# Splitting the first image's opening channel sums between the Scalar and Vector engines, and moving the second image's sums one step later

A Trainium2 kernel in raw Bass, reviewed for correctness before it was run.

## The reference

~~~python
import numpy as np
import jax
import jax.numpy as jnp
def _softmax(x, axis=-1):
    return jax.nn.softmax(x, axis=axis)
def _gelu(x):
    return jax.nn.gelu(x, approximate=True)
def _silu(x):
    return jax.nn.silu(x)
def _sigmoid(x):
    return jax.nn.sigmoid(x)
def _layernorm(x, axis=-1, eps=1e-5):
    m = jnp.mean(x, axis=axis, keepdims=True)
    v = jnp.var(x, axis=axis, keepdims=True)
    return (x - m) / jnp.sqrt(v + eps)
def _scatter_add(tgt, idx, src, axis=0):
    return tgt.at[idx].add(src)
def _segment_sum(src, seg, n):
    return jax.ops.segment_sum(src, seg, n)
kernel_name = 'mk_conv_preact_d4_conv_nchw16_536d5a'
def setup_inputs(seed: int = 0):
    np.random.seed(seed)
    _w = jnp.asarray
    def _rec_inputs():
        import jax
        import jax.numpy as jnp
        _gk = jax.random.key(seed)
        x = -9.26e-05 + 0.9999 * jax.random.normal(jax.random.fold_in(_gk, 1), (16, 16, 384, 384), jnp.float32)
        return x
    x = _rec_inputs()
    def _L0_conv_setup():
        import jax, jax.numpy as jnp
        import numpy as np
        B, CIN, COUT, K, H, W_SP = (16, 16, 16, 3, 384, 384)
        key = jax.random.key(seed)
        k1, k2 = jax.random.split(key)
        x = jax.random.normal(k1, (B, CIN, H, W_SP), dtype=jnp.float32)
        W = jax.random.normal(k2, (COUT, CIN, K, K), dtype=jnp.float32) * 0.05
        return {'x': x, 'W': W}
    _L0_conv_all = _L0_conv_setup()
    _L0_conv_in = {k: v for k, v in _L0_conv_all.items() if k in ('W', )}
    del _L0_conv_all
    def _L1_conv_setup():
        import jax, jax.numpy as jnp
        import numpy as np
        B, CIN, COUT, K, H, W_SP = (16, 16, 16, 3, 384, 384)
        key = jax.random.key(seed)
        k1, k2 = jax.random.split(key)
        x = jax.random.normal(k1, (B, CIN, H, W_SP), dtype=jnp.float32)
        W = jax.random.normal(k2, (COUT, CIN, K, K), dtype=jnp.float32) * 0.05
        return {'x': x, 'W': W}
    _L1_conv_all = _L1_conv_setup()
    _L1_conv_in = {k: v for k, v in _L1_conv_all.items() if k in ('W', )}
    del _L1_conv_all
    def _L2_conv_setup():
        import jax, jax.numpy as jnp
        import numpy as np
        B, CIN, COUT, K, H, W_SP = (16, 16, 16, 3, 384, 384)
        key = jax.random.key(seed)
        k1, k2 = jax.random.split(key)
        x = jax.random.normal(k1, (B, CIN, H, W_SP), dtype=jnp.float32)
        W = jax.random.normal(k2, (COUT, CIN, K, K), dtype=jnp.float32) * 0.05
        return {'x': x, 'W': W}
    _L2_conv_all = _L2_conv_setup()
    _L2_conv_in = {k: v for k, v in _L2_conv_all.items() if k in ('W', )}
    del _L2_conv_all
    def _L3_conv_setup():
        import jax, jax.numpy as jnp
        import numpy as np
        B, CIN, COUT, K, H, W_SP = (16, 16, 16, 3, 384, 384)
        key = jax.random.key(seed)
        k1, k2 = jax.random.split(key)
        x = jax.random.normal(k1, (B, CIN, H, W_SP), dtype=jnp.float32)
        W = jax.random.normal(k2, (COUT, CIN, K, K), dtype=jnp.float32) * 0.05
        return {'x': x, 'W': W}
    _L3_conv_all = _L3_conv_setup()
    _L3_conv_in = {k: v for k, v in _L3_conv_all.items() if k in ('W', )}
    del _L3_conv_all
    return {
        "x": x,
        "L0_conv_W": _L0_conv_in["W"],
        "L1_conv_W": _L1_conv_in["W"],
        "L2_conv_W": _L2_conv_in["W"],
        "L3_conv_W": _L3_conv_in["W"],
    }
def reference(x, L0_conv_W, L1_conv_W, L2_conv_W, L3_conv_W):
    import jax
    import jax.numpy as jnp
    def _L0_conv_ref(x, W):
        import jax, jax.numpy as jnp
        import numpy as np
        B, CIN, COUT, K, H, W_SP = (16, 16, 16, 3, 384, 384)
        b, cin, h, w = x.shape
        cout, _, kh, kw = W.shape
        mask = (x >= 0).astype(x.dtype)
        att = mask.reshape(b, cin, kh, h // kh, kw, w // kw).mean(axis=(3, 5))
        att = att.reshape(b, cin, kh * kw)
        att = kh * kw * jax.nn.softmax(att, axis=2) - 1.0
        att = 1.0 + jax.nn.sigmoid(att).reshape(b, cin, kh, kw)
        wmod = W[None, :, :, :, :] * att[:, None, :, :, :]
        def conv_one(xi, wi):
            return jax.lax.conv_general_dilated(xi[None], wi, window_strides=(1, 1), padding=[(1, 1), (1, 1)], dimension_numbers=('NCHW', 'OIHW', 'NCHW'))[0]
        y = jax.vmap(conv_one)(x, wmod)
        return y
    def _L1_conv_ref(x, W):
        import jax, jax.numpy as jnp
        import numpy as np
        B, CIN, COUT, K, H, W_SP = (16, 16, 16, 3, 384, 384)
        b, cin, h, w = x.shape
        cout, _, kh, kw = W.shape
        mask = (x >= 0).astype(x.dtype)
        att = mask.reshape(b, cin, kh, h // kh, kw, w // kw).mean(axis=(3, 5))
        att = att.reshape(b, cin, kh * kw)
        att = kh * kw * jax.nn.softmax(att, axis=2) - 1.0
        att = 1.0 + jax.nn.sigmoid(att).reshape(b, cin, kh, kw)
        wmod = W[None, :, :, :, :] * att[:, None, :, :, :]
        def conv_one(xi, wi):
            return jax.lax.conv_general_dilated(xi[None], wi, window_strides=(1, 1), padding=[(1, 1), (1, 1)], dimension_numbers=('NCHW', 'OIHW', 'NCHW'))[0]
        y = jax.vmap(conv_one)(x, wmod)
        return y
    def _L2_conv_ref(x, W):
        import jax, jax.numpy as jnp
        import numpy as np
        B, CIN, COUT, K, H, W_SP = (16, 16, 16, 3, 384, 384)
        b, cin, h, w = x.shape
        cout, _, kh, kw = W.shape
        mask = (x >= 0).astype(x.dtype)
        att = mask.reshape(b, cin, kh, h // kh, kw, w // kw).mean(axis=(3, 5))
        att = att.reshape(b, cin, kh * kw)
        att = kh * kw * jax.nn.softmax(att, axis=2) - 1.0
        att = 1.0 + jax.nn.sigmoid(att).reshape(b, cin, kh, kw)
        wmod = W[None, :, :, :, :] * att[:, None, :, :, :]
        def conv_one(xi, wi):
            return jax.lax.conv_general_dilated(xi[None], wi, window_strides=(1, 1), padding=[(1, 1), (1, 1)], dimension_numbers=('NCHW', 'OIHW', 'NCHW'))[0]
        y = jax.vmap(conv_one)(x, wmod)
        return y
    def _L3_conv_ref(x, W):
        import jax, jax.numpy as jnp
        import numpy as np
        B, CIN, COUT, K, H, W_SP = (16, 16, 16, 3, 384, 384)
        b, cin, h, w = x.shape
        cout, _, kh, kw = W.shape
        mask = (x >= 0).astype(x.dtype)
        att = mask.reshape(b, cin, kh, h // kh, kw, w // kw).mean(axis=(3, 5))
        att = att.reshape(b, cin, kh * kw)
        att = kh * kw * jax.nn.softmax(att, axis=2) - 1.0
        att = 1.0 + jax.nn.sigmoid(att).reshape(b, cin, kh, kw)
        wmod = W[None, :, :, :, :] * att[:, None, :, :, :]
        def conv_one(xi, wi):
            return jax.lax.conv_general_dilated(xi[None], wi, window_strides=(1, 1), padding=[(1, 1), (1, 1)], dimension_numbers=('NCHW', 'OIHW', 'NCHW'))[0]
        y = jax.vmap(conv_one)(x, wmod)
        return y
    def _gn(v, G=8, eps=1e-5):
        B_, C_, H_, W_ = v.shape
        g = v.reshape(B_, G, C_ // G, H_, W_)
        m = jnp.mean(g, axis=(2, 3, 4), keepdims=True)
        s = jnp.var(g, axis=(2, 3, 4), keepdims=True)
        return ((g - m) / jnp.sqrt(s + eps)).reshape(v.shape)
    def _ln_c(v, eps=1e-6):
        m = jnp.mean(v, axis=1, keepdims=True)
        s = jnp.var(v, axis=1, keepdims=True)
        return (v - m) / jnp.sqrt(s + eps)
    def _ln_t(v, eps=1e-5):
        m = jnp.mean(v, axis=-1, keepdims=True)
        s = jnp.var(v, axis=-1, keepdims=True)
        return (v - m) / jnp.sqrt(s + eps)
    def _to_tokens(v):
        B_, C_, H_, W_ = v.shape
        return v.reshape(B_, C_, H_ * W_).transpose(0, 2, 1)
    def _from_tokens(t, like):
        B_, C_, H_, W_ = like.shape
        return t.transpose(0, 2, 1).reshape(B_, C_, H_, W_)
    x = x + _L0_conv_ref(_gn(x), L0_conv_W)
    x = x + _L1_conv_ref(_gn(x), L1_conv_W)
    x = x + _L2_conv_ref(_gn(x), L2_conv_W)
    x = x + _L3_conv_ref(_gn(x), L3_conv_W)
    return x
_drawn_inputs = setup_inputs
def setup_inputs(seed=0):
    import zlib
    import numpy as np
    out = dict(_drawn_inputs(seed))
    spreads = {}
    factors = {}
    for name, (base, spread) in spreads.items():
        noise = np.random.default_rng([zlib.crc32(name.encode()), seed]).standard_normal(out[name].shape)
        drawn = base * np.exp(spread * noise) if base else spread * noise
        out[name] = jnp.asarray(drawn.astype(out[name].dtype))
    for name, factor in factors.items():
        out[name] = (out[name] * factor).astype(out[name].dtype)
    return out
~~~

## The kernel before

This version passed the check below.

~~~python
from contextlib import ExitStack
import concourse.bass as bass
from concourse import mybir
F32 = mybir.dt.float32
F16 = mybir.dt.float16
BF16 = mybir.dt.bfloat16
U8 = mybir.dt.uint8
ALU = mybir.AluOpType
ACT = mybir.ActivationFunctionType
AX = mybir.AxisListType
P = 128
B, C, H, W = 16, 16, 384, 384
L = 4
KK = 3
BR = P // C
NB = H // BR
CB = 3
NC = NB // CB
CH = CB * W
RING = 8
CELLS = RING * CB
ROWS = (0, 7, 1, 2, 3, 4, 5, 6)
GROUPS = ((0, 4), (4, 9), (9, 13), (13, 16))
WP = W + 2
HS = BR * C * KK
GROUP = 2
GN = GROUP * H * W
AN = (H // KK) * (W // KK)
NR = KK * KK
EPS = 1e-5
WSCALE = 64.0
SMALL = 384
NMASK = KK * BR
CONSTS = 2 * P + NMASK + 2
MEAN_INCS = 2
PREP_INCS = 10
SCALE_INCS = 2
SPREAD_INCS = 5
WEIGHT_INCS = 4
MODULATIONS = 2
QUAD = RING // 2
PAIR = 2
FIRST_DMAS, SECOND_DMAS, QUAD_DMAS = 6, 4, 6
HALF_DMAS = (SECOND_DMAS + QUAD_DMAS, 2 * QUAD_DMAS)
GROUP_DMAS = BR
class Schedule:
    def __init__(self, mean_after, stats_after, counts, variances, splits, sends):
        self.mean_after = mean_after
        self.stats_after = stats_after
        self.counts = counts
        self.variances = variances
        self.splits = splits
        self.sends = sends
EARLY = {0: [6, 7], 1: [8, 9], **{i: [i + RING] for i in range(2, NC - RING)}}
RESIDENT = Schedule(
    0, 10,
    {i: [i] for i in range(NR)},
    {2: [0, 1], 3: [2, 3], 4: [4, 5], 5: [6, 7], 6: [8, 9], 7: [10], 8: [11, 12, 13], 9: [14, 15]},
    {**EARLY, 11: [16, 17], 12: [18, 19], 13: [20], 14: [21]},
    {0: [(4, QUAD)], 3: [(8, QUAD)], 7: [(12, QUAD)], 12: [(16, PAIR)], 13: [(18, PAIR)]},
)
ARRIVING = Schedule(
    4, 12,
    {4: [0], 5: [1], 6: [2], 7: [3], 8: [4], 9: [5], 10: [6], 11: [7, 8]},
    {5: [0, 1], 6: [2, 3], 7: [4, 5], 8: [6, 7, 8], 9: [9, 10, 11], 10: [12, 13], 11: [14, 15]},
    {**EARLY, 13: [16, 17], 14: [18, 19], 15: [20, 21]},
    {0: [(4, QUAD)], 3: [(8, QUAD)], 7: [(12, QUAD)], 14: [(16, PAIR), (18, PAIR)]},
)
SPLIT_AHEAD = 6
STORES = {4: [0], 9: [1], 13: [2], 16: [3]}
LOADS = {6: [0], 11: [1], 15: [2], 17: [3]}
LAST_SUMS = {16: [9, 10], 17: [11, 12], 19: [13, 14, 15]}
SUMS = ({9: [0, 1, 2, 3], 15: [4, 5, 6, 7, 8], **LAST_SUMS},
        {9: [0, 1, 2, 3], 11: [4, 5, 6], 15: [7, 8], **LAST_SUMS})
def build(nc, x_in, dense_in, border_in, const_in, out):
    with ExitStack() as ctx:
        def sb(name, shape, dt):
            return ctx.enter_context(nc.sbuf_tensor(name, shape, dt))
        def sem(name):
            return ctx.enter_context(nc.semaphore(name))
        img = [sb(f"image{p}", [P, NC * CH], F32) for p in range(2)]
        split = sb("split", [P, 2, CELLS, WP], F16)
        halo = sb("halo", [96, CELLS, WP], F16)
        normed = [sb(f"normed{i}", [P, CH], F32) for i in range(2)]
        wdense = [sb(f"wdense{p}", [P, 2, HS], F16) for p in range(2)]
        wborder = [sb(f"wborder{p}", [96, KK * 2 * C], F16) for p in range(2)]
        dense = sb("dense", [P, HS], F32)
        border = sb("border", [96, KK * 2 * C], F32)
        const = sb("const", [P, CONSTS], F32)
        zeros = sb("zeros", [32, WP], F16)
        over = sb("over", [P, NB // KK * (W // KK)], U8)
        dump = [sb(f"dump{i}", [P, CH], BF16) for i in range(2)]
        sums = [sb(f"sums{p}", [P, NC], F32) for p in range(2)]
        squares = sb("squares", [P, NC], F32)
        counts = sb("counts", [P, NR], F32)
        mean = sb("mean", [P, 1], F32)
        negmean = sb("negmean", [P, 1], F32)
        stats = sb("stats", [P, NC + NR], F32)
        var = sb("var", [P, 1], F32)
        vareps = sb("vareps", [P, 1], F32)
        scale = [sb(f"scale{p}", [P, 1], F32) for p in range(2)]
        shift = [sb(f"shift{p}", [P, 1], F32) for p in range(2)]
        top = sb("top", [P, 1], F32)
        att = [sb(f"att{i}", [P, NR], F32) for i in range(6)]
        esum = sb("esum", [P, 1], F32)
        erec = sb("erec", [P, 1], F32)
        spread = [sb(f"spread{i}", [P, KK, BR], F32) for i in range(3)]
        ps = ctx.enter_context(nc.psum_tensor("ps", [P, 2, CB + 1, 512], F32))
        group_m = const[:, 0:P]
        channel_m = const[:, P:2 * P]
        mask = const[:, 2 * P:2 * P + NMASK].rearrange("p (k r) -> p k r", k=KK)
        neghalf = const[:, 2 * P + NMASK:2 * P + NMASK + 1]
        one = const[:, 2 * P + NMASK + 1:2 * P + NMASK + 2]
        const_loaded = sem("const_loaded")
        zeroed = sem("zeroed")
        loaded = [[sem(f"loaded{p}_{g}") for g in range(len(GROUPS))] for p in range(2)]
        stored = [[sem(f"stored{p}_{g}") for g in range(len(GROUPS))] for p in range(2)]
        fresh_summed = sem("fresh_summed")
        conv_done = sem("conv_done")
        banks_free = sem("banks_free")
        normed_done = sem("normed_done")
        high_done = sem("high_done")
        low_done = sem("low_done")
        halo_done = [sem(f"halo_done{i}") for i in range(RING // QUAD)]
        halo_first = sem("halo_first")
        border_added = sem("border_added")
        mean_psum = sem("mean_psum")
        mean_ready = sem("mean_ready")
        counted = sem("counted")
        squared = sem("squared")
        stats_psum = sem("stats_psum")
        prep = sem("prep")
        scale_ready = sem("scale_ready")
        exps = sem("exps")
        spreaded = sem("spreaded")
        dense_loaded = sem("dense_loaded")
        modulated = sem("modulated")
        weights_ready = sem("weights_ready")
        def chunk(p, c):
            return img[p][:, c * CH:(c + 1) * CH]
        def by_row(ap):
            return ap.rearrange("p (b w) -> p b w", w=W)
        def ring_rows(part, slot):
            return split[:, part, slot * CB:(slot + 1) * CB, 1:1 + W]
        block = ctx.enter_context(nc.Block())
        @block.sync
        def _(sp):
            def transfer(p, g, image, store):
                first, end = GROUPS[g]
                tensor = out if store else x_in
                for slot in reversed(range(BR)):
                    row = first * CB * BR + ROWS[slot]
                    last = row + ((end - first) * CB - 1) * BR
                    dram = tensor[bass.ds(image, 1), :, row:last + 1:BR, :].rearrange("i c b w -> (i c) b w")
                    lane = 32 * (slot // 2) + slot % 2
                    sram = img[p][lane:lane + 2 * C - 1:2, first * CH:end * CH].rearrange("c (b w) -> c b w", w=W)
                    if store:
                        sp.dma_start(dram, sram).then_inc(stored[p][g], 16)
                    else:
                        sp.dma_start(sram, dram).then_inc(loaded[p][g], 16)
            def store(p, g, pair, k):
                sp.wait_ge(banks_free, NC * k + GROUPS[g][1] + 2)
                transfer(p, g, 2 * pair + p, True)
            def load(p, g, pair):
                sp.wait_ge(stored[p][g], 16 * GROUP_DMAS * pair)
                transfer(p, g, 2 * pair + p, False)
            def to_halo(done, side, to, n, both, high):
                cells = slice(to, to + n)
                sp.dma_start(halo[32 * side:32 * side + 32, cells, :], both).then_inc(done, 16)
                sp.dma_start(halo[64 + side:64 + side + 2 * C - 1:2, cells, :], high).then_inc(done, 16)
            def send(done, slot, t, n, side):
                at = slot * CB + t
                to = (at + 1 if side == 0 else at - 1) % CELLS
                lanes = slice(1 - side, 2 * C - side, 2)
                to_halo(done, side, to, n, split[lanes, :, at:at + n, :], split[lanes, 0, at:at + n, :])
            def send_zeros(done, side, to):
                to_halo(done, side, to, 1, zeros[:, :].unsqueeze(1), zeros[0:C, :].unsqueeze(1))
            def send_borders(c, n, number, slot_used):
                slot = c % RING
                done = halo_first if c == 0 else halo_done[slot // QUAD]
                sp.wait_ge(high_done, number + n)
                sp.wait_ge(low_done, number + n)
                if slot == 0:
                    if c == 0:
                        send_zeros(done, 0, 0)
                    else:
                        send(done, slot, 0, 1, 1)
                    send(done, slot, 1, n * CB - 1, 1)
                else:
                    send(done, slot, 0, n * CB, 1)
                if slot_used is not None:
                    sp.wait_ge(conv_done, slot_used)
                if slot + n < RING:
                    send(done, slot, 0, n * CB, 0)
                else:
                    send(done, slot, 0, n * CB - 1, 0)
                    if c + n == NC:
                        send_zeros(done, 1, CELLS - 1)
                    else:
                        send(done, slot, n * CB - 1, 1, 0)
            def load_weights(layer, k):
                sp.wait_ge(weights_ready, WEIGHT_INCS * (k + 1))
                sp.dma_start(dense[:, :], dense_in[bass.ds(layer, 1), :, :].rearrange("l p n -> (l p) n")).then_inc(dense_loaded, 16)
                sp.dma_start(border[:, :], border_in[bass.ds(layer, 1), :, :].rearrange("l p n -> (l p) n")).then_inc(dense_loaded, 16)
            def phase(sch, k, layer_after, jobs):
                for i in range(NC):
                    if i == 3:
                        load_weights(layer_after, k)
                    for job, p, g, pair, ago in jobs.get(i, []):
                        if job == "store":
                            store(p, g, pair, k - ago)
                    for q, n in sch.sends.get(i, []):
                        send_borders(q % NC, n, NC * k + q, NC * k + q + n - RING + 1)
                    for job, p, g, pair, ago in jobs.get(i, []):
                        if job == "load":
                            load(p, g, pair)
            sp.dma_start(const[:, :], const_in).then_inc(const_loaded, 16)
            sp.dma_start(dense[:, :], dense_in[0]).then_inc(dense_loaded, 16)
            sp.dma_start(border[:, :], border_in[0]).then_inc(dense_loaded, 16)
            for g in range(len(GROUPS)):
                transfer(0, g, 0, False)
            for g in range(len(GROUPS)):
                transfer(1, g, 1, False)
            sp.wait_ge(zeroed, 3)
            send_borders(0, PAIR, 0, None)
            send_borders(PAIR, PAIR, PAIR, None)
            def jobs_of(p, pair, more, base):
                jobs = {}
                for i in range(base, base + NC):
                    jobs[i - base] = ([("load", p, g, pair + 1, base // NC) for g in LOADS.get(i, []) if more]
                                      + [("store", p, g, pair, base // NC) for g in STORES.get(i, [])])
                return jobs
            def both(a, b):
                return {i: a.get(i, []) + b.get(i, []) for i in range(NC)}
            def head(pair, previous):
                phase(ARRIVING, 8 * pair, 0, jobs_of(1, pair - 1, True, NC) if previous else {})
                phase(RESIDENT, 8 * pair + 1, 1, {})
            def middle(pair):
                with sp.Fori(1, L - 1) as layer:
                    phase(RESIDENT, 8 * pair + 2 * layer, layer, {})
                    phase(RESIDENT, 8 * pair + 2 * layer + 1, layer + 1, {})
            def tail(pair, more):
                phase(RESIDENT, 8 * pair + 6, L - 1, jobs_of(0, pair, more, 0))
                phase(ARRIVING, 8 * pair + 7, 0, both(jobs_of(0, pair, more, NC), jobs_of(1, pair, more, 0)))
            head(0, False)
            middle(0)
            with sp.Fori(1, B // 2) as pair:
                tail(pair - 1, True)
                head(pair, True)
                middle(pair)
            tail(B // 2 - 1, False)
            for g in STORES[NC]:
                store(1, g, B // 2 - 1, L * B - 1)
            for p in range(2):
                for g in range(len(GROUPS)):
                    sp.wait_ge(stored[p][g], 16 * GROUP_DMAS * (B // 2))
        @block.scalar
        def _(act):
            def fresh(p, c, pair):
                g = [first <= c < end for first, end in GROUPS].index(True)
                act.wait_ge(loaded[p][g], 16 * GROUP_DMAS * (pair + 1))
                before = NC * (2 * pair + p) + c
                if not isinstance(before, int) or before:
                    act.wait_ge(fresh_summed, before)
                nc.scalar.activation(dump[1][:, :], chunk(p, c), ACT.Identity,
                                     accum_out=sums[p][:, c:c + 1]).then_inc(fresh_summed, 1)
            def square(p, c, n):
                act.wait_ge(mean_ready, MEAN_INCS * (n + 1))
                before = NC * n + c
                if not isinstance(before, int) or before:
                    act.wait_ge(squared, before)
                nc.scalar.activation(dump[0][:, :], chunk(p, c), ACT.Square, bias=negmean[:, :],
                                     accum_out=squares[:, c:c + 1]).then_inc(squared, 1)
            def slot_free(k, q):
                if q < RING:
                    return banks_free, NC * k + q - RING + 3
                return conv_done, NC * k + q - RING + 1
            def normalise(p, c, number, free=None):
                if free is not None:
                    act.wait_ge(*free)
                if not isinstance(number, int) or number >= 2:
                    act.wait_ge(low_done, number - 1)
                nc.scalar.activation(normed[c % 2][:, :], chunk(p, c), ACT.Identity, bias=shift[p][:, :],
                                     scale=scale[p][:, :]).then_inc(normed_done, 1)
                nc.scalar.activation(ring_rows(0, c % RING), by_row(chunk(p, c)), ACT.Identity, bias=shift[p][:, :],
                                     scale=scale[p][:, :]).then_inc(high_done, 1)
            def exp_shares(n):
                act.wait_ge(prep, PREP_INCS * n + 5)
                nc.scalar.activation(att[1][:, :], att[0][:, :], ACT.Exp, accum_out=esum[:, :]).then_inc(exps, 1)
            def exp_sigmoid(n):
                act.wait_ge(prep, PREP_INCS * n + 7)
                nc.scalar.activation(att[3][:, :], att[2][:, :], ACT.Exp, bias=one, scale=-float(NR)).then_inc(exps, 1)
            def phase(sch, p, k, sums_due):
                n = k + 1
                for i in range(NC):
                    if i == sch.stats_after:
                        exp_shares(n)
                        exp_sigmoid(n)
                        act.wait_ge(scale_ready, SCALE_INCS * (n + 1))
                    for q in sch.splits.get(i, []):
                        normalise(p if q < NC else 1 - p, q % NC, NC * k + q, slot_free(k, q))
                    for c in sch.variances.get(i, []):
                        square(1 - p, c, n)
                    for fp, c, pair in sums_due.get(i, []):
                        fresh(fp, c, pair)
            act.wait_ge(const_loaded, 16)
            for c in range(NC):
                fresh(0, c, 0)
            for c in range(NC):
                square(0, c, 0)
            exp_shares(0)
            exp_sigmoid(0)
            act.wait_ge(scale_ready, SCALE_INCS)
            act.wait_ge(zeroed, 3)
            for q in range(SPLIT_AHEAD):
                normalise(0, q, q)
            def sums_of(p, pair, base):
                return {i - base: [(p, c, pair + 1) for c in SUMS[p].get(i, [])] for i in range(base, base + NC)}
            def both(a, b):
                return {i: a.get(i, []) + b.get(i, []) for i in range(NC)}
            def head(pair, due):
                phase(ARRIVING, 0, 8 * pair, due)
                phase(RESIDENT, 1, 8 * pair + 1, {})
            def middle(pair):
                with act.Fori(1, L - 1) as layer:
                    phase(RESIDENT, 0, 8 * pair + 2 * layer, {})
                    phase(RESIDENT, 1, 8 * pair + 2 * layer + 1, {})
            head(0, {i: [(1, c, 0) for c in range(4 * i, 4 * i + 4)] for i in range(4)})
            middle(0)
            with act.Fori(1, B // 2) as pair:
                phase(RESIDENT, 0, 8 * pair - 2, sums_of(0, pair - 1, 0))
                phase(ARRIVING, 1, 8 * pair - 1, both(sums_of(0, pair - 1, NC), sums_of(1, pair - 1, 0)))
                head(pair, sums_of(1, pair - 1, NC))
                middle(pair)
            phase(RESIDENT, 0, 4 * B - 2, {})
            act.sem_inc(fresh_summed, NC)
            phase(ARRIVING, 1, 4 * B - 1, {})
        @block.vector
        def _(dve):
            def evacuate(p, c, number):
                dve.wait_ge(conv_done, number + 1)
                for t in range(CB):
                    rows = img[p][0:32, c * CH + t * W:c * CH + (t + 1) * W]
                    nc.vector.scalar_tensor_tensor(
                        out=rows, in0=ps[32 * t:32 * t + 32, c % 2, CB, 0:W], scalar=1.0 / WSCALE, in1=rows,
                        op0=ALU.mult, op1=ALU.add).then_inc(border_added, 1)
                dve.wait_ge(border_added, CB * (number + 1))
                nc.vector.scalar_tensor_tensor(
                    out=by_row(chunk(p, c)), in0=ps[:, c % 2, 0:CB, 0:W], scalar=1.0 / WSCALE, in1=by_row(chunk(p, c)),
                    op0=ALU.mult, op1=ALU.add, accum_out=sums[p][:, c:c + 1]).then_inc(banks_free, 1)
            def take_mean(n, half):
                dve.wait_ge(mean_psum, n + 1)
                nc.vector.tensor_reduce(mean[:, :], ps[:, half, CB, SMALL:SMALL + NC], AX.X, ALU.add).then_inc(mean_ready, 1)
                dve.wait_ge(mean_ready, MEAN_INCS * n + 1)
                nc.vector.tensor_scalar(negmean[:, :], mean[:, :], -1.0, None, ALU.mult).then_inc(mean_ready, 1)
            def count(p, r, n):
                v, h = divmod(r, KK)
                nb, w = NB // KK, W // KK
                dve.wait_ge(counted, NR * n + r)
                region = img[p][:, v * nb * W:(v + 1) * nb * W].rearrange("p (b w) -> p b w", w=W)[:, :, h * w:(h + 1) * w]
                nc.vector.tensor_scalar(over[:, :].rearrange("p (b w) -> p b w", w=w), region, mean[:, :], None,
                                        ALU.is_ge, ALU.add, accum_out=counts[:, r:r + 1]).then_inc(counted, 1)
            def take_stats(n, half):
                dve.wait_ge(stats_psum, n + 1)
                nc.vector.tensor_copy(stats[:, :], ps[:, half, CB, SMALL:SMALL + NC + NR]).then_inc(prep, 1)
                dve.wait_ge(prep, PREP_INCS * n + 1)
                nc.vector.tensor_reduce(var[:, :], stats[:, 0:NC], AX.X, ALU.add).then_inc(prep, 1)
                nc.vector.tensor_reduce(top[:, :], stats[:, NC:NC + NR], AX.X, ALU.max).then_inc(prep, 1)
                dve.wait_ge(prep, PREP_INCS * n + 3)
                nc.vector.tensor_scalar(vareps[:, :], var[:, :], EPS, None, ALU.add).then_inc(prep, 1)
                nc.vector.tensor_scalar(att[0][:, :], stats[:, NC:NC + NR], top[:, :], None, ALU.subtract).then_inc(prep, 1)
            def attention(n):
                dve.wait_ge(exps, 2 * n + 1)
                nc.vector.reciprocal(erec[:, :], esum[:, :]).then_inc(prep, 1)
                dve.wait_ge(prep, PREP_INCS * n + 6)
                nc.vector.tensor_scalar(att[2][:, :], att[1][:, :], erec[:, :], None, ALU.mult).then_inc(prep, 1)
                dve.wait_ge(exps, 2 * n + 2)
                nc.vector.tensor_scalar(att[4][:, :], att[3][:, :], 1.0, None, ALU.add).then_inc(prep, 1)
                dve.wait_ge(prep, PREP_INCS * n + 8)
                nc.vector.reciprocal(att[1][:, :], att[4][:, :]).then_inc(prep, 1)
                dve.wait_ge(prep, PREP_INCS * n + 9)
                nc.vector.tensor_scalar(att[5][:, :], att[1][:, :], WSCALE, WSCALE, ALU.mult, ALU.add).then_inc(prep, 1)
            def low(c, number):
                dve.wait_ge(normed_done, number + 1)
                dve.wait_ge(high_done, number + 1)
                if c == 0 and not isinstance(number, int):
                    dve.wait_ge(low_done, number)
                nc.vector.tensor_tensor(ring_rows(1, c % RING), by_row(normed[c % 2][:, :]), ring_rows(0, c % RING),
                                        ALU.subtract).then_inc(low_done, 1)
            def phase(sch, p, k):
                n = k + 1
                for i in range(NC):
                    evacuate(p, i, NC * k + i)
                    if i == sch.mean_after:
                        take_mean(n, (i + 1) % 2)
                        dve.wait_ge(mean_ready, MEAN_INCS * (n + 1))
                    if i == sch.stats_after:
                        take_stats(n, (i + 1) % 2)
                        attention(n)
                    for r in sch.counts.get(i, []):
                        count(1 - p, r, n)
                    for q in sch.splits.get(i, []):
                        if q >= NC:
                            low(q - NC, NC * k + q)
            nc.vector.memset(split[:, :, :, :], 0.0).then_inc(zeroed, 1)
            nc.vector.memset(halo[:, :, :], 0.0).then_inc(zeroed, 1)
            nc.vector.memset(zeros[:, :], 0.0).then_inc(zeroed, 1)
            dve.sem_inc(banks_free, 2)
            take_mean(0, 0)
            dve.wait_ge(mean_ready, MEAN_INCS)
            for r in range(NR):
                count(0, r, 0)
            take_stats(0, 0)
            attention(0)
            for q in range(SPLIT_AHEAD):
                low(q, q)
            with dve.Fori(0, B // 2) as pair:
                phase(ARRIVING, 0, 8 * pair)
                phase(RESIDENT, 1, 8 * pair + 1)
                with dve.Fori(1, L - 1) as layer:
                    phase(RESIDENT, 0, 8 * pair + 2 * layer)
                    phase(RESIDENT, 1, 8 * pair + 2 * layer + 1)
                phase(RESIDENT, 0, 8 * pair + 6)
                phase(ARRIVING, 1, 8 * pair + 7)
        @block.gpsimd
        def _(pool):
            def spread_attention(n):
                shape = [P, KK, BR]
                value = att[5][:, :].rearrange("p (k x) -> p k x", k=KK)
                base = SPREAD_INCS * n
                pool.wait_ge(prep, PREP_INCS * (n + 1))
                for ky in range(KK):
                    nc.gpsimd.tensor_tensor(spread[ky][:, :, :], mask[:, ky, :].unsqueeze(1).to_broadcast(shape),
                                            value[:, ky, :].unsqueeze(2).to_broadcast(shape), ALU.mult).then_inc(spreaded, 1)
                pool.wait_ge(spreaded, base + 3)
                nc.gpsimd.tensor_tensor(spread[0][:, :, :], spread[0][:, :, :], spread[1][:, :, :], ALU.add).then_inc(spreaded, 1)
                pool.wait_ge(spreaded, base + 4)
                nc.gpsimd.tensor_tensor(spread[0][:, :, :], spread[0][:, :, :], spread[2][:, :, :], ALU.add).then_inc(spreaded, 1)
                pool.wait_ge(spreaded, base + 5)
            def make_scale(p, n):
                pool.wait_ge(prep, PREP_INCS * n + 4)
                nc.gpsimd.tensor_tensor(scale[p][:, :], vareps[:, :], neghalf, ALU.pow).then_inc(scale_ready, 1)
                pool.wait_ge(scale_ready, SCALE_INCS * n + 1)
                nc.gpsimd.tensor_tensor(shift[p][:, :], negmean[:, :], scale[p][:, :], ALU.mult).then_inc(scale_ready, 1)
            def make_weights(p, n):
                spread_attention(n)
                pool.wait_ge(dense_loaded, 32 * (n + 1))
                ws = WEIGHT_INCS * n
                def by_slot(ap):
                    return ap.rearrange("p (a o s) -> p a o s", o=C, s=2)
                factor = spread[0][:, :, :].rearrange("p x (q s) -> p (x q) s", s=2).unsqueeze(2)
                factor = factor.to_broadcast([P, KK * BR // 2, C, 2])
                nc.gpsimd.tensor_tensor(by_slot(wdense[p][:, 0, :]), by_slot(dense[:, :]), factor, ALU.mult).then_inc(weights_ready, 1)
                nc.gpsimd.tensor_tensor(by_slot(dense[:, :]), by_slot(dense[:, :]), factor, ALU.mult).then_inc(modulated, 1)
                value = att[5][0:96, :].rearrange("p (k x) -> p x k", k=KK)[:, :, 0:KK:2].unsqueeze(2).to_broadcast([96, KK, C, 2])
                nc.gpsimd.tensor_tensor(by_slot(wborder[p][:, :]), by_slot(border[:, :]), value, ALU.mult).then_inc(weights_ready, 1)
                nc.gpsimd.tensor_tensor(by_slot(border[:, :]), by_slot(border[:, :]), value, ALU.mult).then_inc(modulated, 1)
                pool.wait_ge(weights_ready, ws + 2)
                pool.wait_ge(modulated, MODULATIONS * (n + 1))
                nc.gpsimd.tensor_tensor(wdense[p][:, 1, :], dense[:, :], wdense[p][:, 0, :], ALU.subtract).then_inc(weights_ready, 1)
                pool.wait_ge(weights_ready, ws + 3)
                nc.gpsimd.tensor_tensor(wborder[p][64:96, :], border[64:96, :], wborder[p][64:96, :], ALU.subtract).then_inc(weights_ready, 1)
            def low(c, number, k):
                pool.wait_ge(normed_done, number + 1)
                pool.wait_ge(high_done, number + 1)
                if c == SPLIT_AHEAD:
                    pool.wait_ge(low_done, number)
                    pool.wait_ge(weights_ready, WEIGHT_INCS * (k + 1))
                nc.gpsimd.tensor_tensor(ring_rows(1, c % RING), by_row(normed[c % 2][:, :]), ring_rows(0, c % RING),
                                        ALU.subtract).then_inc(low_done, 1)
            def phase(sch, p, k):
                for i in range(NC):
                    if i == sch.stats_after:
                        make_scale(1 - p, k + 1)
                        make_weights(1 - p, k + 1)
                    for q in sch.splits.get(i, []):
                        if q < NC:
                            low(q, NC * k + q, k)
            pool.wait_ge(const_loaded, 16)
            make_scale(0, 0)
            make_weights(0, 0)
            with pool.Fori(0, B // 2) as pair:
                phase(ARRIVING, 0, 8 * pair)
                phase(RESIDENT, 1, 8 * pair + 1)
                with pool.Fori(1, L - 1) as layer:
                    phase(RESIDENT, 0, 8 * pair + 2 * layer)
                    phase(RESIDENT, 1, 8 * pair + 2 * layer + 1)
                phase(RESIDENT, 0, 8 * pair + 6)
                phase(ARRIVING, 1, 8 * pair + 7)
        @block.tensor
        def _(pe):
            def sum_means(p, n, half):
                nc.tensor.matmul(ps[:, half, CB, SMALL:SMALL + NC], group_m, sums[p][:, :],
                                 start=True, stop=True).then_inc(mean_psum, 1)
            def sum_stats(n, half):
                pe.wait_ge(squared, NC * (n + 1))
                pe.wait_ge(counted, NR * (n + 1))
                nc.tensor.matmul(ps[:, half, CB, SMALL:SMALL + NC], group_m, squares[:, :], start=True, stop=True)
                nc.tensor.matmul(ps[:, half, CB, SMALL + NC:SMALL + NC + NR], channel_m, counts[:, :],
                                 start=True, stop=True).then_inc(stats_psum, 1)
            def convolve(p, c, k, guard=None):
                slot, half, number = c % RING, c % 2, NC * k + c
                if c == 0:
                    pe.wait_ge(halo_first, 16 * FIRST_DMAS * (k + 1))
                elif c == 1:
                    pe.wait_ge(halo_done[0], 16 * HALF_DMAS[0] * k + 16 * SECOND_DMAS)
                elif c == QUAD - 1:
                    pe.wait_ge(halo_done[1], 16 * HALF_DMAS[1] * k + 16 * QUAD_DMAS)
                elif c == 2 * QUAD - 1:
                    pe.wait_ge(halo_done[0], 16 * HALF_DMAS[0] * (k + 1))
                elif c == 3 * QUAD - 1:
                    pe.wait_ge(halo_done[1], 16 * HALF_DMAS[1] * (k + 1))
                pe.wait_ge(banks_free, number + 1)
                for t in range(CB):
                    at = slot * CB + t
                    for kx in range(KK):
                        for w, v in ((1, 0), (0, 1), (0, 0)):
                            nc.tensor.matmul(ps[:, half, t, 0:W], wdense[p][:, w, kx * P:(kx + 1) * P],
                                             split[:, v, at, kx:kx + W], start=(kx == 0 and w == 1), stop=(kx == KK - 1 and v + w == 0))
                if guard is not None:
                    pe.wait_ge(*guard)
                for kx in range(KK):
                    for t in range(CB):
                        last = nc.tensor.matmul(ps[32 * t:32 * t + 32, half, CB, 0:W], wborder[p][:, kx * 2 * C:(kx + 1) * 2 * C],
                                                halo[:, slot * CB + t, kx:kx + W], start=(kx == 0), stop=(kx == KK - 1))
                last.then_inc(conv_done, 1)
            def phase(sch, p, k, wait_sums):
                n, g = k + 1, NC * k
                pe.wait_ge(weights_ready, WEIGHT_INCS * (k + 1))
                for c in range(NC):
                    guard = None
                    if c == sch.mean_after + 1:
                        guard = (mean_ready, MEAN_INCS * n + 1)
                    if c == sch.stats_after + 1:
                        guard = (prep, PREP_INCS * n + 1)
                    convolve(p, c, k, guard)
                    if c == sch.mean_after:
                        pe.wait_ge(*wait_sums)
                        pe.wait_ge(banks_free, g + c + 2)
                        sum_means(1 - p, n, (c + 1) % 2)
                    if c == sch.stats_after:
                        pe.wait_ge(banks_free, g + c + 2)
                        sum_stats(n, (c + 1) % 2)
            def resident(p, k):
                phase(RESIDENT, p, k, (banks_free, NC * k + 2))
            pe.wait_ge(const_loaded, 16)
            pe.wait_ge(fresh_summed, NC)
            sum_means(0, 0, 0)
            pe.wait_ge(mean_ready, 1)
            sum_stats(0, 0)
            pe.wait_ge(prep, 1)
            with pe.Fori(0, B // 2) as pair:
                phase(ARRIVING, 0, 8 * pair, (fresh_summed, NC * (2 * pair + 2)))
                resident(1, 8 * pair + 1)
                with pe.Fori(1, L - 1) as layer:
                    resident(0, 8 * pair + 2 * layer)
                    resident(1, 8 * pair + 2 * layer + 1)
                resident(0, 8 * pair + 6)
                phase(ARRIVING, 1, 8 * pair + 7, (fresh_summed, NC * (2 * pair + 3)))
def _layouts(weights):
    import numpy as np
    dense = np.zeros((L, BR // 2, C, 2, KK, BR // 2, C, 2), np.float32)
    border = np.zeros((L, 96, KK, C, 2), np.float32)
    for layer, w in enumerate(weights):
        for si, ri in enumerate(ROWS):
            for so, ro in enumerate(ROWS):
                if 0 <= ri - ro + 1 < KK:
                    dense[layer, si // 2, :, si % 2, :, so // 2, :, so % 2] = w[:, :, ri - ro + 1, :].transpose(1, 2, 0)
        for side in range(2):
            taps = w[:, :, (KK - 1) * side, :].transpose(1, 2, 0)
            for part in range(2):
                border[layer, 32 * side + part:32 * side + 32:2, :, :, side] = taps
            border[layer, 64 + side:96:2, :, :, side] = taps
    return dense.reshape(L, P, HS), border.reshape(L, 96, KK * 2 * C)
def _constants():
    import numpy as np
    channel = np.arange(P) % 32 // 2
    const = np.zeros((P, CONSTS), np.float32)
    const[:, 0:P] = (channel[:, None] // GROUP == channel[None, :] // GROUP) / GN
    const[:, P:2 * P] = (channel[:, None] == channel[None, :]) / AN
    mask = np.zeros((P, KK, BR), np.float32)
    for si, ri in enumerate(ROWS):
        for so, ro in enumerate(ROWS):
            if 0 <= ri - ro + 1 < KK:
                mask[32 * (si // 2) + si % 2:32 * (si // 2) + 32:2, ri - ro + 1, so] = 1
    const[:, 2 * P:2 * P + NMASK] = mask.reshape(P, NMASK)
    const[:, 2 * P + NMASK] = -0.5
    const[:, 2 * P + NMASK + 1] = 1
    return const
def kernel(x, L0_conv_W, L1_conv_W, L2_conv_W, L3_conv_W):
    import numpy as np
    import concourse.bacc as bacc
    from concourse.bass_utils import run_bass_kernel_spmd
    nc = bacc.Bacc("TRN2", target_bir_lowering=False, num_devices=1, dynamic_dma_scratch_size=1024)
    dense, border = _layouts([np.asarray(w) for w in (L0_conv_W, L1_conv_W, L2_conv_W, L3_conv_W)])
    arrays = {"x_dram": np.ascontiguousarray(x), "dense_dram": dense, "border_dram": border, "const_dram": _constants()}
    args = [nc.dram_tensor(name, a.shape, mybir.dt.from_np(a.dtype), kind="ExternalInput").ap() for name, a in arrays.items()]
    out = nc.dram_tensor("out_dram", (B, C, H, W), F32, kind="ExternalOutput").ap()
    build(nc, *args, out)
    r = run_bass_kernel_spmd(nc, [arrays], core_ids=[0])
    return r.results[0]["out_dram"]
~~~

## The change

The opening of the kernel has the Scalar engine sum all sixteen chunks of image 0 while the Vector engine sits idle. This version leaves chunks 0 to 9 to the Scalar engine and gives chunks 10 to 15 to Vector `tensor_reduce`, counted on a new semaphore `first_summed`, so the first group mean is ready sooner. The Scalar engine tops up `fresh_summed` by the six increments it no longer earns, which keeps every later threshold unchanged. The first sums of image 1 move from steps 0–3 to steps 1–4 of the opening phase, so early normalisation is not held up by image 1's loads.

~~~diff
--- before.py
+++ after.py
@@ -65,8 +65,9 @@
     {5: [0, 1], 6: [2, 3], 7: [4, 5], 8: [6, 7, 8], 9: [9, 10, 11], 10: [12, 13], 11: [14, 15]},
     {**EARLY, 13: [16, 17], 14: [18, 19], 15: [20, 21]},
     {0: [(4, QUAD)], 3: [(8, QUAD)], 7: [(12, QUAD)], 14: [(16, PAIR), (18, PAIR)]},
 )
+FIRST_BY_SCALAR = 10
 SPLIT_AHEAD = 6
 STORES = {4: [0], 9: [1], 13: [2], 16: [3]}
 LOADS = {6: [0], 11: [1], 15: [2], 17: [3]}
 LAST_SUMS = {16: [9, 10], 17: [11, 12], 19: [13, 14, 15]}
@@ -115,8 +116,9 @@
         zeroed = sem("zeroed")
         loaded = [[sem(f"loaded{p}_{g}") for g in range(len(GROUPS))] for p in range(2)]
         stored = [[sem(f"stored{p}_{g}") for g in range(len(GROUPS))] for p in range(2)]
         fresh_summed = sem("fresh_summed")
+        first_summed = sem("first_summed")
         conv_done = sem("conv_done")
         banks_free = sem("banks_free")
         normed_done = sem("normed_done")
         high_done = sem("high_done")
@@ -137,8 +139,10 @@
         modulated = sem("modulated")
         weights_ready = sem("weights_ready")
         def chunk(p, c):
             return img[p][:, c * CH:(c + 1) * CH]
+        def group_of(c):
+            return [first <= c < end for first, end in GROUPS].index(True)
         def by_row(ap):
             return ap.rearrange("p (b w) -> p b w", w=W)
         def ring_rows(part, slot):
             return split[:, part, slot * CB:(slot + 1) * CB, 1:1 + W]
@@ -256,10 +260,9 @@
                     sp.wait_ge(stored[p][g], 16 * GROUP_DMAS * (B // 2))
         @block.scalar
         def _(act):
             def fresh(p, c, pair):
-                g = [first <= c < end for first, end in GROUPS].index(True)
-                act.wait_ge(loaded[p][g], 16 * GROUP_DMAS * (pair + 1))
+                act.wait_ge(loaded[p][group_of(c)], 16 * GROUP_DMAS * (pair + 1))
                 before = NC * (2 * pair + p) + c
                 if not isinstance(before, int) or before:
                     act.wait_ge(fresh_summed, before)
                 nc.scalar.activation(dump[1][:, :], chunk(p, c), ACT.Identity,
@@ -303,10 +306,11 @@
                         square(1 - p, c, n)
                     for fp, c, pair in sums_due.get(i, []):
                         fresh(fp, c, pair)
             act.wait_ge(const_loaded, 16)
-            for c in range(NC):
+            for c in range(FIRST_BY_SCALAR):
                 fresh(0, c, 0)
+            act.sem_inc(fresh_summed, NC - FIRST_BY_SCALAR)
             for c in range(NC):
                 square(0, c, 0)
             exp_shares(0)
             exp_sigmoid(0)
@@ -324,9 +328,9 @@
             def middle(pair):
                 with act.Fori(1, L - 1) as layer:
                     phase(RESIDENT, 0, 8 * pair + 2 * layer, {})
                     phase(RESIDENT, 1, 8 * pair + 2 * layer + 1, {})
-            head(0, {i: [(1, c, 0) for c in range(4 * i, 4 * i + 4)] for i in range(4)})
+            head(0, {i: [(1, c, 0) for c in range(4 * i - 4, 4 * i)] for i in range(1, 5)})
             middle(0)
             with act.Fori(1, B // 2) as pair:
                 phase(RESIDENT, 0, 8 * pair - 2, sums_of(0, pair - 1, 0))
                 phase(ARRIVING, 1, 8 * pair - 1, both(sums_of(0, pair - 1, NC), sums_of(1, pair - 1, 0)))
@@ -405,8 +409,11 @@
             nc.vector.memset(split[:, :, :, :], 0.0).then_inc(zeroed, 1)
             nc.vector.memset(halo[:, :, :], 0.0).then_inc(zeroed, 1)
             nc.vector.memset(zeros[:, :], 0.0).then_inc(zeroed, 1)
             dve.sem_inc(banks_free, 2)
+            for c in range(FIRST_BY_SCALAR, NC):
+                dve.wait_ge(loaded[0][group_of(c)], 16 * GROUP_DMAS)
+                nc.vector.tensor_reduce(sums[0][:, c:c + 1], chunk(0, c), AX.X, ALU.add).then_inc(first_summed, 1)
             take_mean(0, 0)
             dve.wait_ge(mean_ready, MEAN_INCS)
             for r in range(NR):
                 count(0, r, 0)
@@ -544,8 +551,9 @@
             def resident(p, k):
                 phase(RESIDENT, p, k, (banks_free, NC * k + 2))
             pe.wait_ge(const_loaded, 16)
             pe.wait_ge(fresh_summed, NC)
+            pe.wait_ge(first_summed, NC - FIRST_BY_SCALAR)
             sum_means(0, 0, 0)
             pe.wait_ge(mean_ready, 1)
             sum_stats(0, 0)
             pe.wait_ge(prep, 1)
~~~

## The check

The check is the build for the chip, then a run in the instruction-level simulator with its race detector on. The run must end, and the outputs must be finite and agree with the reference within bounds. The ways it can end:

A. it passes
B. a data race: two accesses to the same memory (SBUF, PSUM or DRAM) that nothing orders, a PSUM bank conflict among them
C. a semaphore race: a wait that different increments can meet, or an increment or clear that is not ordered with a wait and can change what the wait sees
D. deadlock or hang: instructions wait on each other for ever, whether the build finds the cycle, the simulator stops, or the run times out
E. NaN or inf turns up in an output or on the way
F. wrong values: finite, but they differ from the reference by more than the check allows
G. a read of memory that was never written or still holds another tile's data, or an access out of bounds
H. the build refuses the kernel: no space, an operand or instruction that the hardware rules do not allow, or a check of the builder such as low-precision accumulation
I. the chip stops the program with an error

## The review, before the run

**`sums[0]`: writers and reader.** The Scalar engine writes columns 0–9. The Vector engine writes columns 10–15 through `for c in range(FIRST_BY_SCALAR, NC)`. All sixteen are covered and no bytes are shared.

The reader is `sum_means(0, 0, 0)`, behind both `pe.wait_ge(fresh_summed, NC)` and `pe.wait_ge(first_summed, NC - FIRST_BY_SCALAR)`. The second needs all six reductions. The next writer of these columns is `evacuate`, which waits on `conv_done`. The Tensor engine raises that only after this matmul, so write-after-read is closed.

**Loads of image 0.** `group_of` gives group 2 for chunks 10–12 and group 3 for 13–15. Each group gets eight DMAs of 16, so the Vector wait of `16 * GROUP_DMAS` = 128 needs all of them.

The Scalar engine now never waits directly on `loaded[0][3]` for the first image, since chunk 9 lies in group 2. Yet `square(0, 13..15, 0)` and `normalise` read that data. The order is transitive: `loaded[0][3]` to Vector, `first_summed` to Tensor, `mean_psum` to Vector, `mean_ready` to Scalar. `square` waits for `mean_ready` at 2, so this is safe. The reload of group 3 comes after stores gated by `banks_free`, hence after the Vector wait. No later DMA increment can meet that wait.

**`fresh_summed` counts.** Ten activations plus `act.sem_inc(fresh_summed, NC - FIRST_BY_SCALAR)` give 16. Image 1's first `fresh` has `before` = 16. The opening phase ends at 32, which matches `NC * (2 * pair + 2)` at pair 0. The final total is 16·16 + 16 = 272, which matches the last phase's `NC * (2 * 7 + 3)`.

**The place that deserves least trust** is that `sem_inc`. It directly follows activation 9, and nothing waits for that activation first. The value can go 9, 10, 16 or 9, 15, 16. A wait for 10 would be ambiguous, but `fresh(0, c, 0)` waits on 1 to 9 and the next waits are at 16. Reaching 16 takes all ten activations in either order.

The remaining risk is the increment overtaking the wait for 9 before activation 9. It is later in the same engine's program than that `act.wait_ge`, so it should follow it. The older uses, `dve.sem_inc(banks_free, 2)` and the final `act.sem_inc(fresh_summed, NC)`, do not sit this close to a pending increment of the same semaphore.

**`dump[1]`.** Activation 9 and image 1's first activation both write it. The wait for 16 includes activation 9's completion.

**Moved sums and deadlock.** Image 1's chunks now run at steps 1–4, four per step, covering 0–15. ARRIVING has `mean_after` = 4, so the Tensor engine convolves chunk 4 and then waits for 32.

At step 4 the Scalar engine first normalises chunk 12, which waits for `conv_done` 5. That is conv 4, already issued before the Tensor engine's wait. It then sums chunks 12–15. Step 5 is the first to need anything later: chunk 13 waits for conv 5, whose guard needs `mean_ready` 3. The last sums are issued before that, so no cycle forms. One step later would have deadlocked.

Earlier steps hold as well. Chunks 6 and 7 use the two initial `banks_free` credits, and chunks 8–11 wait on convs 0–3. Conv 3's halo needs no chunk beyond 7.

**Start-up cycle.** Vector reductions wait only on DMAs that the sync engine issues before its first wait. Scalar issues its `sem_inc` before `square` blocks on `mean_ready`. No cycle.

**Image 1's counts.** `count(1, 0, 1)` follows the mean, which follows all sixteen Scalar sums and so all its loads.

**Instruction rules and numerics.** `tensor_reduce` takes fp32 `[128, 1152]` in SBUF to fp32 `[128, 1]`, in the argument form `take_mean` already uses. Outputs of successive reductions are disjoint. The sums are plain fp32 in another order. One more semaphore fits among the 256 on the core, of which some are reserved, and no SBUF is added.

Chances: A 88%, B 3%, C 4%, D 2%, E 0.5%, F 1%, G 0.5%, H 0.5%, I 0.5%.

Forecast: A

## The result

The version passed the check.

## Which parts matter

Each of these was run through the same check:

- the change without its part at lines 409 to 548 (from `take_mean(0, 0)`) of the kernel before: read memory that it had not written, or went out of bounds ("RuntimeError: Attempt to read data for sbuf tensor sums0 (id: 23) accessed memory that's partially uninitialized")

## Why

The version holds because two counters now guard one matmul, and each must be complete before that matmul reads.

**Columns of `sums[0]`.** For this first mean, the Scalar engine fills columns 0–9, and columns 10–15 come only from `nc.vector.tensor_reduce(sums[0][:, c:c + 1], chunk(0, c), AX.X, ALU.add).then_inc(first_summed, 1)`. `sum_means(0, 0, 0)` reads all sixteen.

After the change, `pe.wait_ge(fresh_summed, NC)` no longer means that sixteen columns exist. It means ten activations plus a bare increment of six. The missing meaning is restored by `pe.wait_ge(first_summed, NC - FIRST_BY_SCALAR)`.

The run with a part left out decides this place. Its range, 409 to 548, reaches from the Vector insertion to the Tensor insertion, so it covers both the reductions and that wait. The topped-up `fresh_summed` then let the matmul through, and the simulator reported `sums0` as "partially uninitialized". Had only the reductions gone, the wait for six could never have been met, so the reported read fits both being absent. Removing the wait alone is not run; by the code the matmul would then be unordered with the six Vector writes.

**Count of `fresh_summed`.** `act.sem_inc(fresh_summed, NC - FIRST_BY_SCALAR)` brings 10 to 16. Image 1 starts at `before` = 16, the opening phase ends at 32, and the last threshold of 272 is 256 from sixteen images plus the closing 16.

Without this line a hang follows by the code (not run). On the Scalar engine `square(0, 0, 0)` comes after the ten sums and waits for `mean_ready` at 2. On the Tensor engine the wait for 16 stands before `sum_means`. The mean would need the matmul, the matmul a count of 16, and nothing else would raise it until the Scalar engine moved on.

The increment sits directly behind activation 9 with no wait for it. By the counts that is harmless here: every earlier wait on this semaphore is at 9 or below, earlier in the Scalar program, and orders only overwrites of `dump[1]`, which nothing reads; the next are at 16, which needs all ten activations in either order.

**Loads.** Chunks 13–15 of image 0 lie in group 3, for which the Scalar engine no longer waits at the start. The order passes through `dve.wait_ge(loaded[0][group_of(c)], 16 * GROUP_DMAS)`, then `first_summed`, the mean matmul, `take_mean`, and `mean_ready`, for which `square` waits. The Vector wait asks for 128, the full total of eight DMAs.

**Moved sums.** `for i in range(1, 5)` puts image 1's last sums at step 4, equal to `mean_after` in `ARRIVING`. At that step the Scalar engine first normalises chunk 12, which needs `conv_done` 5. The Tensor engine runs convolution 4 before it waits for 32, so the sums are reached.

One step later would hang by the code (not run). At step 5 the Scalar engine would place chunk 13's wait for `conv_done` 6 before the last four sums. The Tensor engine places its wait for 32 before convolution 5. Each would wait for what stands behind the other's wait.

**Not settled.** The one reduced run removes neither the `sem_inc` nor the moved steps. No timing is shown, so the intended gain is unproved.

## On a chip

The pass does not show that the start is faster on a chip, since no timing is given. The Trainium skill's PSUM page says that a sequencer instruction waits only for earlier work to be dispatched, so the bare `sem_inc` may land before activation 9 completes; the code's counts allow that order, but no chip run is shown.

## The review in hindsight

The forecast of A was right. The deciding step was to treat the two waits before `sum_means(0, 0, 0)` as separate conditions and note that "The second needs all six reductions." The run without that part failed on `sums0`, the tensor that holds these columns; the message does not name the columns.

The review named the `sem_inc` as the least trusted place and closed it with counts: "Reaching 16 takes all ten activations in either order." The passing run, made with the race detector on, agrees.

It also worked out the deadlock margin of the moved sums against `conv_done` 5 and convolution 5, instead of only checking the total of 32. No step in the review is contradicted by the runs.

## What to carry to other kernels

When part of a counted job moves to another engine and the old semaphore is topped up by hand without waiting for that part, that semaphore no longer proves that the moved part is done. Check that every reader also waits for the new producer; here, with the moved work and its wait left out, the topped-up count let the reader through to memory nobody had written. Trace, too, consumers that relied indirectly on the waits the moved work used to make, such as a wait on a load.
